# A change to a kernel

A Trainium2 kernel in raw Bass for eight cores. Each change is traced through the code before it is run; then its result is given, and at the end why.

## The inputs

From the reference program:

~~~python
kernel_name = 'mk_seq_postln_d1_jaxref_1024_720e92'
def setup_inputs(seed: int = 0):
    np.random.seed(seed)
    _w = jnp.asarray
    def _L0_attn_setup():
        import jax, jax.numpy as jnp
        import numpy as np
        EPS_LAM = 1e-08
        LN_EPS = 1e-05
        def _linear_recurrence(lam, values):
            B, T, D = values.shape
            a = jnp.broadcast_to(lam[None, None, :], (B, T, D))
            def combine(e1, e2):
                a1, b1 = e1
                a2, b2 = e2
                return (a1 * a2, a2 * b1 + b2)
            _, h = jax.lax.associative_scan(combine, (a, values), axis=1)
            return h
        key = jax.random.key(seed)
        ks = jax.random.split(key, 8)
        B, T, D = (8, 8192, 1024)
        x = jax.random.normal(ks[0], (B, T, D), dtype=jnp.float32)
        log_lambda_raw = jax.random.normal(ks[1], (D,), dtype=jnp.float32) * 0.5 - 1.0
        Wb = jax.random.normal(ks[2], (D, D), dtype=jnp.float32) / np.sqrt(D)
        bb = jnp.zeros((D,), dtype=jnp.float32)
        Wc = jax.random.normal(ks[3], (D, D), dtype=jnp.float32) / np.sqrt(D)
        bc = jnp.zeros((D,), dtype=jnp.float32)
        gamma = jnp.ones((D,), dtype=jnp.float32)
        beta = jnp.zeros((D,), dtype=jnp.float32)
        return {'x': x, 'log_lambda_raw': log_lambda_raw, 'Wb': Wb, 'bb': bb, 'Wc': Wc, 'bc': bc, 'gamma': gamma, 'beta': beta}
    _L0_attn_in = _L0_attn_setup()
    def _L0_ffn_setup():
        import jax, jax.numpy as jnp
        import numpy as np
        INT8_MAX = 127.0
        def _absmax_scale(x, axes):
            amax = jnp.max(jnp.abs(x), axis=axes, keepdims=True)
            return jnp.maximum(amax, 1e-12) / INT8_MAX
        key = jax.random.key(seed)
        k1, k2 = jax.random.split(key)
        lhs = jax.random.normal(k1, (4, 8192, 1024), dtype=jnp.float32)
        rhs = jax.random.normal(k2, (1024, 1024), dtype=jnp.float32)
        return {'lhs': lhs, 'rhs': rhs}
    _L0_ffn_in = _L0_ffn_setup()
    _d = {
        "L0_attn_x": _L0_attn_in["x"],
        "L0_attn_log_lambda_raw": _L0_attn_in["log_lambda_raw"],
        "L0_attn_Wb": _L0_attn_in["Wb"],
        "L0_attn_bb": _L0_attn_in["bb"],
        "L0_attn_Wc": _L0_attn_in["Wc"],
        "L0_attn_bc": _L0_attn_in["bc"],
        "L0_attn_gamma": _L0_attn_in["gamma"],
        "L0_attn_beta": _L0_attn_in["beta"],
        "L0_ffn_rhs": _L0_ffn_in["rhs"],
    }
    _x0 = _d["L0_attn_x"]
    _d["L0_attn_x"] = jax.random.normal(jax.random.fold_in(jax.random.key(seed), 1), (8, 8192, 1024), dtype=_x0.dtype)
    del _x0
    return _d
~~~

## The kernel

This version passes the check below.

~~~python
import contextlib
import numpy as np
import concourse.bass as bass
import concourse.mybir as mybir
from concourse.bass_utils import run_bass_kernel_spmd
F32 = mybir.dt.float32
BF16 = mybir.dt.bfloat16
AF = mybir.ActivationFunctionType
OP = mybir.AluOpType
AX = mybir.AxisListType
C23 = 12582912.0
C52 = 6755399441055744.0
LN_EPS = 1e-5
D = 1024
NDT = D // 128
CT = 256
def build_nc(T=8192):
    NT = T // 128
    NCH = T // CT
    NH = 2 * NCH
    nc = bass.Bass("TRN2", target_bir_lowering=False)
    xd = nc.dram_tensor("x", [T, D], F32, kind="ExternalInput")
    xTd = nc.dram_tensor("xT", [NH, 128, 4 * CT], F32, kind="ExternalInput")
    wbTd = nc.dram_tensor("wbT", [4, 128, NDT * 256], F32, kind="ExternalInput")
    wcTd = nc.dram_tensor("wcT", [D, D], F32, kind="ExternalInput")
    rhsTd = nc.dram_tensor("rhsT", [D, D], F32, kind="ExternalInput")
    lrd = nc.dram_tensor("lraw", [128, NDT], F32, kind="ExternalInput")
    bbd = nc.dram_tensor("bb", [128, NDT], F32, kind="ExternalInput")
    bcd = nc.dram_tensor("bc", [D], F32, kind="ExternalInput")
    gad = nc.dram_tensor("gamma", [D], F32, kind="ExternalInput")
    bed = nc.dram_tensor("beta", [D], F32, kind="ExternalInput")
    yd = nc.dram_tensor("y", [T, D], F32, kind="ExternalOutput")
    with contextlib.ExitStack() as stk:
        E = stk.enter_context
        def sbt(name, shape, dt=F32):
            return E(nc.sbuf_tensor(name, shape, dt))
        def sems(names):
            return [E(nc.semaphore(n)) for n in names.split()]
        wbh = sbt("wbh", [128, NDT * D], BF16)
        wbl = sbt("wbl", [128, NDT * D], BF16)
        wsh = sbt("wsh", [128, 7 * 4 * 512], BF16)
        wsl = sbt("wsl", [128, 7 * 4 * 512], BF16)
        qrs = sbt("qrs", [128, NDT * D], BF16)
        gam = sbt("gam", [128, D])
        bet = sbt("bet", [128, D])
        bcr = sbt("bcr", [128, D])
        csr = sbt("csr", [128, D])
        XT = [sbt(f"XT{i}", [128, 4 * CT]) for i in range(2)]
        xh = sbt("xh", [128, NDT * CT], BF16)
        xl = sbt("xl", [128, NDT * CT], BF16)
        gS = sbt("gS", [128, NDT * CT])
        car = sbt("car", [128, NDT])
        Sb = [sbt(f"Sb{i}", [128, 512]) for i in range(2)]
        ah = sbt("ah", [128, 7 * 512], BF16)
        al = sbt("al", [128, 7 * 512], BF16)
        pool = sbt("pool", [128, 8 * D])
        qb = [sbt(f"qb{i}", [128, D], BF16) for i in range(2)]
        qT = [sbt(f"qT{i}", [128, D], BF16) for i in range(2)]
        junk = sbt("junk", [128, D], BF16)
        idf = sbt("idf", [128, 128])
        small = sbt("small", [128, 64])
        stats = [sbt(f"stats{p}", [128, 32]) for p in range(4)]
        def pl(i, n=1):
            return pool[:, i * D:(i + n) * D]
        X = [pl(0), pl(1)]
        Z = [pl(2), pl(3), pl(4), pl(5)]
        Tb, Aq = pl(6), pl(7)
        def xrow(i):
            return X[i % 2] if i < NT - 2 else XT[i % 2][:]
        def zt(i):
            return Z[i % 4] if i < NT - 2 else (xh, xl)[i % 2][:].bitcast(F32)
        ST = [pl(2 * n, 2) for n in range(4)]
        RS = [csr[:], Z[2], Z[3], Tb, Aq, csr[:], Z[2], Z[3]]
        WT = [qrs[:].bitcast(F32)[:, i * 2048:(i + 1) * 2048] for i in range(2)]
        G = gS[:].rearrange("p (k t) -> p k t", k=NDT)
        def gq(tile, half):
            return G[:, half * 4:half * 4 + 4, tile * 128:tile * 128 + 128]
        def blocks(t):
            return t.rearrange("p (k t) -> p k t", k=4)
        def piece(w, r):
            return blocks(w[:, r * 512:(r + 1) * 512])
        PSRC = [gq(0, 0), blocks(Sb[0][:]), gq(0, 1), blocks(Sb[1][:]), gq(0, 1), gq(1, 0), gq(1, 1)]
        WP = [2, 4, 0, 5, 1, 3, 6]
        def wcomb(w, m, k):
            return w[:, (m * 4 + k) * 512:(m * 4 + k + 1) * 512]
        def wcombs(w, m0, m1, k):
            return w[:].rearrange("p (m k f) -> p m k f", m=7, k=4)[:, m0:m1, k, :]
        def col(o, w=1):
            return small[:, o:o + w]
        lamc, omc, bbc, nbb, csc, ics = (col(8 * j, 8) for j in range(6))
        wS, wN, cxc, i127, eps, ncx = (col(48 + j) for j in range(6))
        u12 = col(56, 4)
        SCI = {nm: j for j, nm in enumerate(
            ("szn0", "szn1", "mu1", "be1", "sq1", "va1", "rs1", "sr1", "mu2", "be2", "sq2", "va2", "rs2",
             "nm2", "am", "sro", "ivs", "sr2", "mu3", "be3", "sq3", "va3", "rs3", "nm3"))}
        def sc(i, nm):
            o = SCI[nm]
            return stats[i % 4][:, o:o + 1]
        ps1 = [E(nc.psum_tensor(f"psa{i}", [128, 512], F32)) for i in range(3)]
        ps2 = [E(nc.psum_tensor(f"psb{i}", [128, 512], F32)) for i in range(3)]
        ps3 = [E(nc.psum_tensor(f"psc{i}", [128, 512], F32)) for i in range(2)]
        ld_lam, ld_bb, ld_g, ld_be, ld_bc = sems("ld_lam ld_bb ld_g ld_be ld_bc")
        ld_wb = sems("ld_wb0 ld_wb1 ld_wb2 ld_wb3 ld_wb4")
        ld_wc = sems("ld_wc0 ld_wc1 ld_wc2 ld_wc3")
        ld_r = sems("ld_r0 ld_r1 ld_r2 ld_r3 ld_r4 ld_r5 ld_r6 ld_r7")
        ld_xT = sems("ld_xT0 ld_xT1")
        ld_x = sems("ld_x0 ld_x1")
        st_y = sems("st_y0 st_y1 st_y2 st_y3")
        g_iota, v_id, v_set, a_lam, v_om, a_wh, v_wl = sems("g_iota v_id v_set a_lam v_om a_wh v_wl")
        a_sc, v_T, a_cr, a_cs, v_cr, v_cs2 = sems("a_sc v_T a_cr a_cs v_cr v_cs2")
        a_bb, p_bc, v_bc = sems("a_bb p_bc v_bc")
        v_mx, v_cs, a_rA, a_rq, p_cs, a_csr = sems("v_mx v_cs a_rA a_rq p_cs a_csr")
        ld_rT = sems("ld_rT0 ld_rT1")
        a_xh, g_xl, p_m1, v_scan, v_car, v_S, a_ph, g_pl = sems("a_xh g_xl p_m1 v_scan v_car v_S a_ph g_pl")
        g_xc, g_xb, p_m2, v_z, v_s1, v_t, a_s1, v_r1 = sems("g_xc g_xb p_m2 v_z v_s1 v_t a_s1 v_r1")
        v_s2, a_s2, a_nm2, a_n2, v_am, a_A, v_q = sems("v_s2 a_s2 a_nm2 a_n2 v_am a_A v_q")
        ld_qT = sems("ld_qT0 ld_qT1")
        p_m3, v_t3, v_r2, v_s3, a_s3, a_nm3, a_y = sems("p_m3 v_t3 v_r2 v_s3 a_s3 a_nm3 a_y")
        def quarter(w, n, k0=0, k1=NDT):
            return w[:].rearrange("p (k f) -> p k f", k=NDT)[:, k0:k1, n * 256:(n + 1) * 256]
        def stq(n, k0=0, k1=NDT):
            return ST[n].rearrange("p (k f) -> p k f", k=NDT)[:, k0:k1, :]
        with nc.Block() as blk:
            @blk.sync
            def _(e):
                def load_xT(m):
                    if m >= 2:
                        e.wait_ge(a_xh, m - 1)
                        e.wait_ge(g_xl, m - 1)
                    e.dma_start(XT[m % 2][:], xTd.ap()[m]).then_inc(ld_xT[m % 2], 16)
                def load_x(i):
                    if i >= NT - 2:
                        e.wait_ge(a_xh, i + 1)
                        e.wait_ge(g_xl, i + 1)
                        e.wait_ge(g_xc, i - 1)
                    elif i >= 2:
                        e.wait_ge(v_r1, i - 1)
                    else:
                        wc_gone(0)
                    e.dma_start(xrow(i), bass.AP(xd, i * 128 * D, [[D, 128], [1, D]])).then_inc(ld_x[i % 2], 16)
                def load_wc(n):
                    e.wait_ge(v_wl, n + 1)
                    e.dma_start(ST[n].rearrange("p (k f) -> p k f", k=2),
                                bass.AP(wcTd, n * 128 * D, [[D, 128], [512 * D, 2], [1, D]])).then_inc(ld_wc[n], 16)
                def wc_gone(n):
                    e.wait_ge(a_cr, 2 * n + 2)
                    e.wait_ge(v_T, 4 * n + 4)
                    e.wait_ge(v_cr, 2 * n + 2)
                def load_r(j):
                    if 1 <= j < 5:
                        wc_gone(2 + (j - 1) // 2)
                    elif j >= 5:
                        e.wait_ge(a_rq, j - 4)
                    e.dma_start(RS[j], bass.AP(rhsTd, j * 128 * D, [[D, 128], [1, D]])).then_inc(ld_r[j], 16)
                def turn_r(j):
                    if j == 0:
                        e.wait_ge(a_cs, 4)
                        e.wait_ge(v_cs2, 4)
                    e.wait_ge(a_rq, j + 1)
                    e.dma_start_transpose(qrs[:].rearrange("p (k f) -> p k f", k=NDT)[:, :, j * 128:(j + 1) * 128],
                                          qT[j % 2][:]).then_inc(ld_rT[j % 2], 16)
                def turn_q(i):
                    if i >= 2:
                        e.wait_ge(p_m3, 2 * (i - 2) + 2)
                    else:
                        e.wait_ge(ld_rT[i], 64)
                    e.wait_ge(v_q, i + 1)
                    e.dma_start_transpose(qT[i % 2][:].rearrange("p (k f) -> p k f", k=NDT),
                                          qb[i % 2][:]).then_inc(ld_qT[i % 2], 16)
                def store_y(i):
                    e.wait_ge(a_y, i + 1)
                    e.dma_start(bass.AP(yd, i * 128 * D, [[D, 128], [1, D]]), zt(i)).then_inc(st_y[i % 4], 16)
                load_xT(0)
                e.dma_start(ST[0][:, 0:1024], wbTd.ap()[0, :, 0:1024]).then_inc(ld_wb[0], 16)
                e.dma_start(ST[0][:, 1024:2048], wbTd.ap()[0, :, 1024:2048]).then_inc(ld_wb[4], 16)
                load_xT(1)
                for n in range(1, 4):
                    e.dma_start(ST[n], wbTd.ap()[n]).then_inc(ld_wb[n], 16)
                load_xT(2)
                load_xT(3)
                for n in range(4):
                    load_wc(n)
                load_r(0)
                load_xT(4)
                load_xT(5)
                e.dma_start(bcr[:], bass.AP(bcd, 0, [[0, 128], [1, D]])).then_inc(ld_bc, 16)
                load_x(0)
                e.dma_start(bet[:], bass.AP(bed, 0, [[0, 128], [1, D]])).then_inc(ld_be, 16)
                load_x(1)
                load_r(1)
                load_r(2)
                load_r(3)
                load_r(4)
                e.dma_start(gam[:], bass.AP(gad, 0, [[0, 128], [1, D]])).then_inc(ld_g, 16)
                for j in range(3):
                    turn_r(j)
                    load_r(5 + j)
                turn_r(3)
                turn_r(4)
                for c in range(NCH - 1):
                    load_x(2 * c + 2)
                    if c == NCH - 2:
                        load_x(NT - 1)
                    if c == 0:
                        turn_r(5)
                    if c + 3 < NCH:
                        load_xT(2 * c + 6)
                    if c == 0:
                        turn_r(6)
                    if c + 3 < NCH:
                        load_xT(2 * c + 7)
                    if c == 0:
                        turn_r(7)
                    if c:
                        store_y(2 * c - 2)
                    turn_q(2 * c)
                    if c:
                        store_y(2 * c - 1)
                    if c < NCH - 2:
                        load_x(2 * c + 3)
                    turn_q(2 * c + 1)
                turn_q(NT - 2)
                store_y(NT - 4)
                turn_q(NT - 1)
                for i in range(NT - 3, NT):
                    store_y(i)
                for r in range(4):
                    e.wait_ge(st_y[r], 16 * (NT // 4))
            @blk.gpsimd
            def _(e):
                e.iota(idf[:], [[1, 128]], channel_multiplier=0,
                       allow_small_or_imprecise_dtypes=True).then_inc(g_iota, 1)
                e.iota(junk[:, 0:128], [[0, 128]], channel_multiplier=1,
                       allow_small_or_imprecise_dtypes=True).then_inc(g_iota, 1)
                def x_lo(m):
                    c, h = m // 2, m % 2
                    e.wait_ge(a_xh, m + 1)
                    if c >= 2:
                        e.wait_ge(p_m1, 4 * c)
                    hi, lo = (ah, al) if c == 0 else (xh, xl)
                    e.tensor_tensor(lo[:, h * 1024:(h + 1) * 1024], XT[m % 2][:],
                                    hi[:, h * 1024:(h + 1) * 1024], OP.subtract).then_inc(g_xl, 1)
                def g_lo(c, r):
                    e.wait_ge(a_ph, 7 * c + r + 1)
                    e.tensor_tensor(piece(al, r), PSRC[r], piece(ah, r), OP.subtract).then_inc(g_pl, 1)
                def x_bc(i):
                    e.wait_ge(ld_x[i % 2], 16 * (i // 2 + 1))
                    if i < 2:
                        e.wait_ge(a_cr, 4)
                        e.wait_ge(v_T, 8)
                        e.wait_ge(v_cr, 4)
                        e.wait_ge(v_bc, 2)
                    elif i < 4:
                        e.wait_ge(a_rq, i + 5)
                    if i >= NT - 2:
                        e.wait_ge(p_m1, 4 * NCH)
                    elif i >= 4:
                        e.wait_ge(st_y[i % 4], 16 * (i // 4))
                    e.tensor_tensor(zt(i), xrow(i), bcr[:], OP.add).then_inc(g_xc, 1)
                def x_beta(i):
                    e.wait_ge(g_xc, i + 1)
                    if i == 0:
                        e.wait_ge(ld_be, 16)
                    e.tensor_tensor(xrow(i), xrow(i), bet[:], OP.add).then_inc(g_xb, 1)
                for m in range(4):
                    x_lo(m)
                for r in range(7):
                    g_lo(0, r)
                x_bc(0)
                x_bc(1)
                x_beta(0)
                x_beta(1)
                for c in range(NCH - 1):
                    for r in range(3):
                        g_lo(c + 1, r)
                    if c + 2 < NCH:
                        x_lo(2 * c + 4)
                    g_lo(c + 1, 3)
                    g_lo(c + 1, 4)
                    if c + 2 < NCH:
                        x_lo(2 * c + 5)
                    g_lo(c + 1, 5)
                    g_lo(c + 1, 6)
                    for i in (2 * c + 2, 2 * c + 3):
                        x_bc(i)
                        x_beta(i)
            @blk.tensor
            def _(e):
                def mm1(c, g):
                    n = 4 * c + g
                    b = n % 3
                    hi, lo = (ah, al) if c == 0 else (xh, xl)
                    if g == 0:
                        e.wait_ge(a_xh, 2 * c + 1)
                    if n >= 3:
                        e.wait_ge(v_scan, 2 * (n - 3) + 2)
                    idx = 0
                    for t, (wt, xt) in enumerate(((wbh, hi), (wbl, hi), (wbh, lo))):
                        if t == 1 and c == 0:
                            e.wait_ge(v_wl, g + 1)
                        if t == 2 and g == 0:
                            e.wait_ge(g_xl, 2 * c + 2)
                        for kk in range(NDT):
                            if t == 0 and kk % 4 == 0 and c == 0:
                                e.wait_ge(a_wh, 1 + kk // 4 if g == 0 else g + 2)
                            if t == 0 and kk == 4 and g == 0:
                                e.wait_ge(a_xh, 2 * c + 2)
                            for jo in range(2):
                                j = 2 * g + jo
                                ins = e.matmul(ps1[b][:, jo * CT:(jo + 1) * CT],
                                               wt[:, kk * D + j * 128: kk * D + (j + 1) * 128],
                                               xt[:, kk * CT:(kk + 1) * CT],
                                               start=(idx == 0), stop=(idx == 47))
                                idx += 1
                    ins.then_inc(p_m1, 1)
                def bias_row(h):
                    idx = 0
                    for u, m, us in (((qT[0], 2, 2), (qT[1], 0, 4)), ((qT[0], 3, 2), (junk, 1, 6)))[h]:
                        e.wait_ge(a_bb, 4 * us)
                        for t, (uo, wt) in enumerate(((0, wsh), (512, wsh), (0, wsl))):
                            for kk in range(4):
                                if m == 2 and t == 0:
                                    e.wait_ge(a_cr, 2 * kk + 2)
                                if m == 2 and t == 2:
                                    e.wait_ge(v_cr, 2 * kk + 1)
                                if m == 0 and t == 2:
                                    e.wait_ge(v_cr, 2 * kk + 2)
                                if m == 3 and t == 0:
                                    e.wait_ge(a_cs, kk + 1)
                                if m == 3 and t == 2:
                                    e.wait_ge(v_cs2, kk + 1)
                                ins = e.matmul(ps3[h][:], u[:, uo + kk * 128:uo + (kk + 1) * 128],
                                               wcomb(wt, m, kk), start=(idx == 0), stop=(idx == 23))
                                idx += 1
                    ins.then_inc(p_bc, 1)
                def scale_row():
                    e.wait_ge(v_cs, 16)
                    e.wait_ge(v_bc, 2)
                    e.wait_ge(v_id, 1)
                    for j in range(NDT):
                        ins = e.transpose(ps3[j // 4][:, (j % 4) * 128:(j % 4 + 1) * 128],
                                          csc[:, j:j + 1].broadcast_to([128, 128]), idf[:])
                    ins.then_inc(p_cs, 1)
                def prod(c, r):
                    bank = ps2[(0, 1, 2, 0, 1, 0, 2)[r]]
                    if c or r >= 3:
                        e.wait_ge(v_z, 8 * c + (-1, -3, 0, 1, 2, 4, 3)[r])
                    e.wait_ge(a_ph, 7 * c + r + 1)
                    idx = 0
                    for t, (gt, wt) in enumerate(((ah, wsh), (ah, wsl), (al, wsh))):
                        if t == 2:
                            e.wait_ge(g_pl, 7 * c + r + 1)
                        for kk in range(4):
                            ins = e.matmul(bank[:], gt[:, r * 512 + kk * 128:r * 512 + (kk + 1) * 128],
                                           wcomb(wt, WP[r], kk),
                                           start=(idx == 0 and r in (0, 1, 2, 6)),
                                           stop=(idx == 11), skip_group_check=True)
                            idx += 1
                    ins.then_inc(p_m2, 1)
                def mm3(i, h, ps=ps3):
                    if i == 0:
                        e.wait_ge(a_csr, h + 1)
                        e.wait_ge(ld_rT[0], 64)
                        e.wait_ge(ld_rT[1], 64)
                    elif i == NT - 3:
                        e.wait_ge(v_scan, 8 * NCH)
                    elif i > NT - 3:
                        e.wait_ge(v_t3, 2 * (i - 2) + h + 1)
                    else:
                        e.wait_ge(v_t3, 2 * (i - 1) + h + 1)
                    e.wait_ge(ld_qT[i % 2], 16 * (i // 2 + 1))
                    for kk in range(NDT):
                        ins = e.matmul(ps[h][:], qT[i % 2][:, kk * 128:(kk + 1) * 128],
                                       qrs[:, kk * D + h * 512: kk * D + (h + 1) * 512],
                                       start=(kk == 0), stop=(kk == NDT - 1))
                    ins.then_inc(p_m3, 1)
                for g in range(4):
                    mm1(0, g)
                for g in range(3):
                    mm1(1, g)
                bias_row(0)
                prod(0, 0)
                bias_row(1)
                for c in range(NCH - 1):
                    if c:
                        mm1(c + 1, 3)
                        prod(c, 0)
                    prod(c, 1)
                    prod(c, 2)
                    if c == 0:
                        mm1(1, 3)
                    if c:
                        mm3(2 * c - 2, 0)
                        mm3(2 * c - 2, 1)
                    prod(c, 3)
                    prod(c, 4)
                    if c:
                        mm3(2 * c - 1, 0)
                        mm3(2 * c - 1, 1)
                    prod(c, 5)
                    prod(c, 6)
                    if c + 2 < NCH:
                        mm1(c + 2, 0)
                        mm1(c + 2, 1)
                        if c == 0:
                            scale_row()
                        mm1(c + 2, 2)
                for r in range(7):
                    prod(NCH - 1, r)
                for i in range(NT - 4, NT):
                    mm3(i, 0, ps1 if i % 2 else ps3)
                    mm3(i, 1, ps1 if i % 2 else ps3)
            @blk.vector
            def _(e):
                def w_lo(n):
                    e.wait_ge(a_wh, n + 2)
                    e.tensor_tensor(quarter(wbl, n), stq(n), quarter(wbh, n), OP.subtract).then_inc(v_wl, 1)
                def wc_sums(n):
                    b, t, om = ST[n], WT[n % 2], omc[:, n:n + 1]
                    e.wait_ge(a_sc, n + 1)
                    if n >= 2:
                        e.wait_ge(a_cs, n - 1)
                        e.wait_ge(v_cs2, n - 1)
                    e.scalar_tensor_tensor(t[:, 0:512], b[:, 512:1024], om, b[:, 1536:2048],
                                           OP.mult, OP.subtract).then_inc(v_T, 1)
                    e.wait_ge(v_T, 4 * n + 1)
                    e.scalar_tensor_tensor(t[:, 1024:1536], b[:, 0:512], om, t[:, 0:512],
                                           OP.mult, OP.subtract).then_inc(v_T, 1)
                    e.wait_ge(v_T, 4 * n + 2)
                    e.tensor_tensor(t[:, 512:1024], b[:, 1536:2048], t[:, 1024:1536], OP.subtract).then_inc(v_T, 1)
                    e.tensor_tensor(t[:, 1536:2048], b[:, 1024:1536], t[:, 1024:1536], OP.subtract).then_inc(v_T, 1)
                def wc_lo_raw(n):
                    e.wait_ge(a_cr, 2 * n + 2)
                    e.scalar_tensor_tensor(wcomb(wsl, 2, n), ST[n][:, 0:512], omc[:, n:n + 1], wcomb(wsh, 2, n),
                                           OP.mult, OP.subtract).then_inc(v_cr, 1)
                    e.tensor_tensor(wcombs(wsl, 0, 2, n), ST[n][:, D:2 * D].rearrange("p (m f) -> p m f", m=2),
                                    wcombs(wsh, 0, 2, n), OP.subtract).then_inc(v_cr, 1)
                def wc_lo_sum(n):
                    e.wait_ge(a_cs, n + 1)
                    e.wait_ge(v_T, 4 * n + 4)
                    e.tensor_tensor(wcombs(wsl, 3, 7, n), WT[n % 2].rearrange("p (m f) -> p m f", m=4),
                                    wcombs(wsh, 3, 7, n), OP.subtract).then_inc(v_cs2, 1)
                def bc_add(h):
                    e.wait_ge(p_bc, h + 1)
                    if h == 0:
                        e.wait_ge(ld_bc, 16)
                    e.tensor_tensor(bcr[:, h * 512:(h + 1) * 512], ps3[h][:],
                                    bcr[:, h * 512:(h + 1) * 512], OP.add).then_inc(v_bc, 1)
                def rhs_max(j):
                    e.wait_ge(ld_r[j], 16)
                    e.tensor_reduce(csc[:, j:j + 1], RS[j], AX.X, OP.max,
                                    apply_absolute_value=True).then_inc(v_mx, 1)
                    e.wait_ge(v_mx, j + 1)
                    e.tensor_scalar(csc[:, j:j + 1], csc[:, j:j + 1], 1e-12, i127, OP.max, OP.mult).then_inc(v_cs, 1)
                    e.wait_ge(v_cs, 2 * j + 1)
                    e.reciprocal(ics[:, j:j + 1], csc[:, j:j + 1]).then_inc(v_cs, 1)
                def scan(n):
                    c, g = n // 4, n % 4
                    e.wait_ge(p_m1, n + 1)
                    if c:
                        e.wait_ge(a_ph, 7 * c - 1 + g // 2)
                        e.wait_ge(g_pl, 7 * c - 1 + g // 2)
                        e.wait_ge(v_car, c)
                    for jo in range(2):
                        j = 2 * g + jo
                        e.tensor_tensor_scan(gS[:, j * CT:(j + 1) * CT],
                                             lamc[:, j:j + 1].broadcast_to([128, CT]),
                                             ps1[n % 3][:, jo * CT:(jo + 1) * CT],
                                             car[:, j:j + 1] if c else nbb[:, j:j + 1],
                                             OP.mult, OP.add).then_inc(v_scan, 1)
                def carry(c):
                    e.wait_ge(v_scan, 8 * c + 8)
                    e.tensor_copy(car[:].unsqueeze(2), G[:, :, CT - 1:CT]).then_inc(v_car, 1)
                def sum1(c):
                    e.wait_ge(v_scan, 8 * c + 8)
                    e.tensor_tensor(blocks(Sb[0][:]), gq(1, 0), gq(1, 1), OP.add).then_inc(v_S, 1)
                def sum2(c):
                    e.wait_ge(v_S, 4 * c + 1)
                    e.tensor_tensor(blocks(Sb[1][:]), blocks(Sb[0][:]), gq(0, 0), OP.subtract).then_inc(v_S, 1)
                    e.wait_ge(v_car, c + 1)
                    e.tensor_tensor(gq(1, 0), gq(1, 0), gq(0, 0), OP.subtract).then_inc(v_S, 1)
                def sum4(c):
                    e.wait_ge(v_S, 4 * c + 2)
                    e.wait_ge(a_ph, 7 * c + 3)
                    e.wait_ge(g_pl, 7 * c + 3)
                    e.tensor_tensor(gq(0, 1), gq(0, 1), blocks(Sb[1][:]), OP.subtract).then_inc(v_S, 1)
                def evac(c, n):
                    r, bank, tile, half = ((0, 0, 0, 0), (1, 1, 1, 1), (2, 2, 0, 0), (3, 0, 0, 1), (4, 1, 0, 1),
                                           (5, 0, 1, 0), (5, 0, 1, 1), (6, 2, 1, 0))[n]
                    i = 2 * c + tile
                    e.wait_ge(p_m2, 7 * c + r + 1)
                    zh = zt(i)[:, half * 512:(half + 1) * 512]
                    if n in (0, 1, 3, 5):
                        e.wait_ge(g_xc, i + 1)
                        e.tensor_tensor(zh, ps2[bank][:], zh, OP.add).then_inc(v_z, 1)
                    else:
                        e.wait_ge(v_z, 8 * c + (0, 0, 1, 0, 4, 0, 2, 6)[n])
                        e.scalar_tensor_tensor(zh, ps2[bank][:], 1.0, zh, OP.mult, OP.add,
                                               accum_out=sc(i, f"szn{half}")).then_inc(v_z, 1)
                def mean_bias(mu, be, vsem, n):
                    e.wait_ge(vsem, n)
                    e.scalar_tensor_tensor(be, mu, mu, eps, OP.mult, OP.subtract, reverse1=True).then_inc(vsem, 1)
                def norm1_t(i):
                    if i == 0:
                        e.wait_ge(a_rq, 4)
                    e.wait_ge(v_z, 8 * (i // 2) + (8 if i % 2 else 5))
                    e.tensor_scalar(sc(i, "mu1"), sc(i, "szn0"), sc(i, "szn1"), -1.0 / D,
                                    OP.add, OP.mult).then_inc(v_s1, 1)
                    mean_bias(sc(i, "mu1"), sc(i, "be1"), v_s1, 2 * i + 1)
                    if i == 0:
                        e.wait_ge(ld_g, 16)
                    e.scalar_tensor_tensor(Tb, zt(i), sc(i, "mu1"), gam[:], OP.add, OP.mult).then_inc(v_t, 1)
                def norm1_r(i):
                    e.wait_ge(v_t, i + 1)
                    e.wait_ge(a_s1, 3 * i + 3)
                    e.wait_ge(g_xb, i + 1)
                    e.scalar_tensor_tensor(zt(i), Tb, sc(i, "rs1"), xrow(i), OP.mult, OP.add,
                                           accum_out=sc(i, "sr1")).then_inc(v_r1, 1)
                    e.wait_ge(v_r1, i + 1)
                    e.tensor_scalar(sc(i, "mu2"), sc(i, "sr1"), -1.0 / D, None, OP.mult).then_inc(v_s2, 1)
                    mean_bias(sc(i, "mu2"), sc(i, "be2"), v_s2, 2 * i + 1)
                def absmax(i):
                    e.wait_ge(a_n2, i + 1)
                    e.tensor_reduce(sc(i, "am"), zt(i), AX.X, OP.max, apply_absolute_value=True).then_inc(v_am, 1)
                    e.wait_ge(v_am, 3 * i + 1)
                    e.tensor_scalar(sc(i, "sro"), sc(i, "am"), 1e-12, i127, OP.max, OP.mult).then_inc(v_am, 1)
                    e.wait_ge(v_am, 3 * i + 2)
                    e.reciprocal(sc(i, "ivs"), sc(i, "sro")).then_inc(v_am, 1)
                def q_round(i):
                    e.wait_ge(a_A, i + 1)
                    if i >= 2:
                        e.wait_ge(ld_qT[i % 2], 16 * (i // 2))
                    e.tensor_scalar(qb[i % 2][:], Aq, cxc, None, OP.subtract).then_inc(v_q, 1)
                def mm3_evac(i, ps=ps3):
                    t = Tb if i < NT - 4 else wbl[:, 0:2 * D].bitcast(F32)
                    if i == NT - 4:
                        e.wait_ge(p_m1, 4 * NCH)
                    for h in range(2):
                        e.wait_ge(p_m3, 2 * i + h + 1)
                        if h == 0:
                            e.wait_ge(v_am, 3 * i + 2)
                            e.wait_ge(a_csr, 2)
                        e.scalar_tensor_tensor(t[:, h * 512:(h + 1) * 512], ps[h][:], sc(i, "sro"),
                                               csr[:, h * 512:(h + 1) * 512], OP.mult, OP.mult).then_inc(v_t3, 1)
                    e.wait_ge(v_t3, 2 * i + 2)
                    e.wait_ge(a_A, i + 1)
                    e.scalar_tensor_tensor(zt(i), t, 1.0, zt(i), OP.mult, OP.add,
                                           accum_out=sc(i, "sr2")).then_inc(v_r2, 1)
                    e.wait_ge(v_r2, i + 1)
                    e.tensor_scalar(sc(i, "mu3"), sc(i, "sr2"), -1.0 / D, None, OP.mult).then_inc(v_s3, 1)
                    mean_bias(sc(i, "mu3"), sc(i, "be3"), v_s3, 2 * i + 1)
                e.memset(wS, 1.0).then_inc(v_set, 1)
                e.memset(i127, 127.0).then_inc(v_set, 1)
                e.memset(eps, LN_EPS).then_inc(v_set, 1)
                e.wait_ge(v_set, 3)
                e.reciprocal(i127, i127).then_inc(v_set, 1)
                e.tensor_scalar(wS, wS, C52, C52, OP.add, OP.subtract).then_inc(v_set, 1)
                e.wait_ge(v_set, 5)
                e.tensor_scalar(wN, wS, -1.0, 1.0, OP.mult, OP.add).then_inc(v_set, 1)
                e.tensor_scalar(cxc, wS, C52, C23, OP.mult, OP.bypass).then_inc(v_set, 1)
                e.wait_ge(v_set, 7)
                e.scalar_tensor_tensor(cxc, wN, C23, cxc, OP.mult, OP.add).then_inc(v_set, 1)
                e.wait_ge(v_set, 8)
                e.tensor_scalar(ncx, cxc, -1.0, None, OP.mult).then_inc(v_set, 1)
                e.wait_ge(g_iota, 2)
                e.tensor_tensor(idf[:], idf[:], junk[:, 0:128], OP.is_equal).then_inc(v_id, 1)
                w_lo(0)
                e.wait_ge(a_lam, 1)
                e.tensor_scalar(omc, lamc, -1.0, 1.0, OP.mult, OP.add).then_inc(v_om, 1)
                w_lo(1)
                e.wait_ge(v_om, 1)
                e.tensor_scalar(ics, omc, 1e-30, None, OP.max).then_inc(v_om, 1)
                e.wait_ge(v_om, 2)
                e.reciprocal(ics, ics).then_inc(v_om, 1)
                e.wait_ge(v_om, 3)
                e.wait_ge(ld_bb, 16)
                e.tensor_tensor(bbc, bbc, ics, OP.mult).then_inc(v_om, 1)
                e.wait_ge(v_om, 4)
                e.tensor_scalar(nbb, bbc, -1.0, None, OP.mult).then_inc(v_om, 1)
                e.wait_ge(v_om, 5)
                e.tensor_tensor(u12, bbc[:, 0:4], bbc[:, 4:8], OP.add).then_inc(v_om, 1)
                w_lo(2)
                e.wait_ge(v_om, 6)
                e.wait_ge(v_id, 1)
                e.wait_ge(v_set, 9)
                scan(0)
                w_lo(3)
                scan(1)
                wc_sums(0)
                scan(2)
                scan(3)
                carry(0)
                sum1(0)
                sum2(0)
                wc_lo_raw(0)
                wc_sums(1)
                sum4(0)
                wc_lo_raw(1)
                wc_lo_raw(2)
                wc_lo_sum(0)
                wc_lo_raw(3)
                scan(4)
                wc_sums(2)
                bc_add(0)
                wc_lo_sum(1)
                wc_sums(3)
                scan(5)
                wc_lo_sum(2)
                scan(6)
                wc_lo_sum(3)
                rhs_max(0)
                scan(7)
                rhs_max(1)
                bc_add(1)
                carry(1)
                sum1(1)
                evac(0, 0)
                sum2(1)
                rhs_max(2)
                evac(0, 1)
                rhs_max(3)
                evac(0, 2)
                rhs_max(4)
                evac(0, 3)
                sum4(1)
                evac(0, 4)
                norm1_t(0)
                norm1_r(0)
                rhs_max(5)
                evac(0, 5)
                evac(0, 6)
                rhs_max(6)
                absmax(0)
                evac(0, 7)
                rhs_max(7)
                norm1_t(1)
                q_round(0)
                norm1_r(1)
                scan(8)
                absmax(1)
                scan(9)
                q_round(1)
                scan(10)
                for c in range(1, NCH - 1):
                    a, b = 2 * c, 2 * c + 1
                    scan(4 * c + 7)
                    carry(c + 1)
                    sum1(c + 1)
                    evac(c, 0)
                    sum2(c + 1)
                    evac(c, 1)
                    evac(c, 2)
                    mm3_evac(a - 2)
                    evac(c, 3)
                    sum4(c + 1)
                    evac(c, 4)
                    norm1_t(a)
                    norm1_r(a)
                    mm3_evac(a - 1)
                    evac(c, 5)
                    evac(c, 6)
                    absmax(a)
                    evac(c, 7)
                    if c + 2 == NCH:
                        break
                    norm1_t(b)
                    q_round(a)
                    norm1_r(b)
                    scan(4 * c + 8)
                    absmax(b)
                    scan(4 * c + 9)
                    q_round(b)
                    scan(4 * c + 10)
                evac(NCH - 1, 0)
                norm1_t(NT - 3)
                q_round(NT - 4)
                evac(NCH - 1, 1)
                norm1_r(NT - 3)
                evac(NCH - 1, 2)
                evac(NCH - 1, 3)
                absmax(NT - 3)
                evac(NCH - 1, 4)
                norm1_t(NT - 2)
                q_round(NT - 3)
                norm1_r(NT - 2)
                evac(NCH - 1, 5)
                evac(NCH - 1, 6)
                evac(NCH - 1, 7)
                absmax(NT - 2)
                norm1_t(NT - 1)
                q_round(NT - 2)
                mm3_evac(NT - 4)
                norm1_r(NT - 1)
                mm3_evac(NT - 3, ps1)
                absmax(NT - 1)
                q_round(NT - 1)
                mm3_evac(NT - 2)
                mm3_evac(NT - 1, ps1)
            @blk.scalar
            def _(e):
                def x_hi(m):
                    c, h = m // 2, m % 2
                    e.wait_ge(ld_xT[m % 2], 16 * (m // 2 + 1))
                    if c >= 2:
                        e.wait_ge(p_m1, 4 * c)
                    hi = ah if c == 0 else xh
                    e.copy(hi[:, h * 1024:(h + 1) * 1024], XT[m % 2][:]).then_inc(a_xh, 1)
                def w_hi(n):
                    if n == 0:
                        for k0 in (0, 4):
                            e.wait_ge(ld_wb[k0], 16)
                            e.copy(quarter(wbh, 0, k0, k0 + 4), stq(0, k0, k0 + 4)).then_inc(a_wh, 1)
                    else:
                        e.wait_ge(ld_wb[n], 16)
                        e.copy(quarter(wbh, n), stq(n)).then_inc(a_wh, 1)
                def wc_scale(n):
                    e.wait_ge(ld_wc[n], 16)
                    if n == 0:
                        e.wait_ge(v_om, 1)
                    e.activation(ST[n][:, D:2 * D], ST[n][:, D:2 * D], AF.Copy,
                                 scale=omc[:, n + 4:n + 5]).then_inc(a_sc, 1)
                def wc_hi_raw(n):
                    e.wait_ge(a_sc, n + 1)
                    e.copy(wcombs(wsh, 0, 2, n), ST[n][:, D:2 * D].rearrange("p (m f) -> p m f", m=2)).then_inc(a_cr, 1)
                    e.activation(wcomb(wsh, 2, n), ST[n][:, 0:512], AF.Copy, scale=omc[:, n:n + 1]).then_inc(a_cr, 1)
                def bb_parts(n):
                    u, dst = ((bbc[:, 0:4], qT[0]), (bbc[:, 4:8], qT[1]), (u12, junk))[n]
                    if n == 0:
                        e.wait_ge(v_om, 6)
                        e.wait_ge(v_id, 1)
                    for j in range(4):
                        e.activation(dst[:, j * 128:(j + 1) * 128], idf[:], AF.Identity,
                                     bias=u[:, j:j + 1], scale=0.0).then_inc(a_bb, 1)
                    for j in range(4):
                        e.wait_ge(a_bb, 8 * n + j + 1)
                        e.activation(dst[:, 512 + j * 128:512 + (j + 1) * 128], dst[:, j * 128:(j + 1) * 128],
                                     AF.Identity, bias=u[:, j:j + 1], scale=-1.0).then_inc(a_bb, 1)
                def wc_hi_sum(n):
                    e.wait_ge(v_T, 4 * n + 4)
                    e.copy(wcombs(wsh, 3, 7, n), WT[n % 2].rearrange("p (m f) -> p m f", m=4)).then_inc(a_cs, 1)
                def g_hi(c, r):
                    if c:
                        e.wait_ge(p_m2, 7 * (c - 1) + r + 1)
                    elif r == 0:
                        e.wait_ge(p_m1, 4)
                    if r == 0:
                        e.wait_ge(v_scan, 8 * c + 4)
                    elif r in (2, 6):
                        e.wait_ge(v_scan, 8 * c + 8)
                    else:
                        e.wait_ge(v_S, 4 * c + {1: 1, 3: 2, 5: 3, 4: 4}[r])
                    e.copy(piece(ah, r), PSRC[r]).then_inc(a_ph, 1)
                def rhs_A(j):
                    e.wait_ge(v_cs, 2 * j + 2)
                    e.activation(RS[j], RS[j], AF.Identity, bias=cxc, scale=ics[:, j:j + 1]).then_inc(a_rA, 1)
                def rhs_q(j):
                    e.wait_ge(a_rA, j + 1)
                    if j < 2:
                        e.wait_ge(p_bc, 2)
                    else:
                        e.wait_ge(ld_rT[j % 2], 16 * (j // 2))
                    e.activation(qT[j % 2][:], RS[j], AF.Identity, bias=ncx, scale=1.0).then_inc(a_rq, 1)
                def rstd(i, t, vsem, asem):
                    sq, be, va, rs = (sc(i, x + t) for x in ("sq", "be", "va", "rs"))
                    e.wait_ge(asem, 3 * i + 1)
                    e.wait_ge(vsem, 2 * i + 2)
                    e.activation(va, sq, AF.Ln, bias=be, scale=1.0 / D).then_inc(asem, 1)
                    e.wait_ge(asem, 3 * i + 2)
                    e.activation(rs, va, AF.Exp, bias=0.0, scale=-0.5).then_inc(asem, 1)
                def norm1(i):
                    e.wait_ge(v_z, 8 * (i // 2) + (8 if i % 2 else 5))
                    e.activation(junk[:], zt(i), AF.Square, accum_out=sc(i, "sq1")).then_inc(a_s1, 1)
                    rstd(i, "1", v_s1, a_s1)
                def norm2(i):
                    e.wait_ge(v_r1, i + 1)
                    e.activation(junk[:], zt(i), AF.Square, accum_out=sc(i, "sq2")).then_inc(a_s2, 1)
                    rstd(i, "2", v_s2, a_s2)
                    e.wait_ge(a_s2, 3 * i + 3)
                    e.activation(sc(i, "nm2"), sc(i, "mu2"), AF.Copy, scale=sc(i, "rs2")).then_inc(a_nm2, 1)
                    e.wait_ge(a_nm2, i + 1)
                    e.activation(zt(i), zt(i), AF.Identity, bias=sc(i, "nm2"),
                                 scale=sc(i, "rs2")).then_inc(a_n2, 1)
                def scale_q(i):
                    e.wait_ge(a_n2, i + 1)
                    e.wait_ge(v_am, 3 * i + 3)
                    if i:
                        e.wait_ge(v_q, i)
                    else:
                        e.wait_ge(a_rq, 5)
                    e.activation(Aq, zt(i), AF.Identity, bias=cxc, scale=sc(i, "ivs")).then_inc(a_A, 1)
                def norm3(i):
                    e.wait_ge(v_r2, i + 1)
                    e.activation(junk[:], zt(i), AF.Square, accum_out=sc(i, "sq3")).then_inc(a_s3, 1)
                    rstd(i, "3", v_s3, a_s3)
                    e.wait_ge(a_s3, 3 * i + 3)
                    e.activation(sc(i, "nm3"), sc(i, "mu3"), AF.Copy, scale=sc(i, "rs3")).then_inc(a_nm3, 1)
                    e.wait_ge(a_nm3, i + 1)
                    e.activation(zt(i), zt(i), AF.Identity, bias=sc(i, "nm3"),
                                 scale=sc(i, "rs3")).then_inc(a_y, 1)
                e.dma_start(lamc, lrd.ap()).then_inc(ld_lam, 16)
                e.dma_start(bbc, bbd.ap()).then_inc(ld_bb, 16)
                x_hi(0)
                e.wait_ge(ld_lam, 16)
                e.activation(lamc, lamc, AF.Sigmoid).then_inc(a_lam, 1)
                w_hi(0)
                x_hi(1)
                w_hi(1)
                w_hi(2)
                x_hi(2)
                w_hi(3)
                x_hi(3)
                wc_scale(0)
                wc_hi_raw(0)
                wc_scale(1)
                wc_hi_sum(0)
                wc_hi_raw(1)
                for r in range(4):
                    g_hi(0, r)
                wc_scale(2)
                wc_hi_raw(2)
                bb_parts(0)
                wc_scale(3)
                wc_hi_raw(3)
                bb_parts(1)
                wc_hi_sum(1)
                for r in range(4, 7):
                    g_hi(0, r)
                bb_parts(2)
                wc_hi_sum(2)
                wc_hi_sum(3)
                rhs_A(0)
                rhs_A(1)
                x_hi(4)
                x_hi(5)
                g_hi(1, 0)
                rhs_q(0)
                g_hi(1, 1)
                rhs_A(2)
                rhs_q(1)
                g_hi(1, 2)
                rhs_A(3)
                rhs_q(2)
                g_hi(1, 3)
                rhs_A(4)
                rhs_q(3)
                norm1(0)
                g_hi(1, 4)
                rhs_q(4)
                norm2(0)
                rhs_A(5)
                g_hi(1, 5)
                rhs_A(6)
                rhs_q(5)
                scale_q(0)
                g_hi(1, 6)
                rhs_A(7)
                rhs_q(6)
                norm1(1)
                rhs_q(7)
                norm2(1)
                scale_q(1)
                e.wait_ge(p_cs, 1)
                e.wait_ge(a_rq, 6)
                for h in range(2):
                    e.copy(csr[:, h * 512:(h + 1) * 512], ps3[h][:]).then_inc(a_csr, 1)
                for c in range(1, NCH - 1):
                    a, b = 2 * c, 2 * c + 1
                    if c + 2 < NCH:
                        x_hi(2 * c + 4)
                        x_hi(2 * c + 5)
                    for r in range(4):
                        g_hi(c + 1, r)
                    norm1(a)
                    norm3(a - 2)
                    g_hi(c + 1, 4)
                    norm2(a)
                    g_hi(c + 1, 5)
                    scale_q(a)
                    g_hi(c + 1, 6)
                    norm1(b)
                    norm3(a - 1)
                    norm2(b)
                    scale_q(b)
                norm1(NT - 2)
                norm2(NT - 2)
                scale_q(NT - 2)
                norm1(NT - 1)
                norm3(NT - 4)
                norm2(NT - 1)
                scale_q(NT - 1)
                for i in range(NT - 3, NT):
                    norm3(i)
    return nc
def kernel(L0_attn_x, L0_attn_log_lambda_raw, L0_attn_Wb, L0_attn_bb,
           L0_attn_Wc, L0_attn_bc, L0_attn_gamma, L0_attn_beta, L0_ffn_rhs):
    B, T, _ = L0_attn_x.shape
    nc = build_nc(T=T)
    nc.finalize()
    def quarters(w):
        return np.ascontiguousarray(np.asarray(w).T.reshape(NDT, 128, 4, 256).transpose(2, 1, 0, 3)).reshape(4, 128, -1)
    def halves(x):
        x = x.reshape(T // CT, CT, 2, 4, 128).transpose(0, 2, 4, 3, 1)
        return np.ascontiguousarray(x).reshape(T // CT * 2, 128, 4 * CT)
    base = {
        "wbT": quarters(L0_attn_Wb),
        "wcT": np.ascontiguousarray(np.asarray(L0_attn_Wc).T),
        "rhsT": np.ascontiguousarray(np.asarray(L0_ffn_rhs).T),
        "lraw": np.ascontiguousarray(np.asarray(L0_attn_log_lambda_raw).reshape(NDT, 128).T),
        "bb": np.ascontiguousarray(np.asarray(L0_attn_bb).reshape(NDT, 128).T),
        "bc": np.ascontiguousarray(np.asarray(L0_attn_bc)),
        "gamma": np.ascontiguousarray(np.asarray(L0_attn_gamma)),
        "beta": np.ascontiguousarray(np.asarray(L0_attn_beta)),
    }
    x = np.asarray(L0_attn_x)
    in_maps = [dict(base, x=np.ascontiguousarray(x[b]), xT=halves(x[b]))
               for b in range(B)]
    res = run_bass_kernel_spmd(nc, in_maps, core_ids=list(range(B)))
    return np.stack([np.asarray(res.results[b]["y"]) for b in range(B)], axis=0)
~~~

## The check

Each version is built for the chip and then run in the instruction-level simulator with its race detector on. The run must end, and the outputs must be finite and agree with the reference within bounds. A version can fail by a data race, a semaphore race, a deadlock, NaN or inf, wrong values, a read of memory that it has not written, or a refusal by the build. The simulator fills memory that was never written with NaN and refuses most reads of bytes that still belong to an earlier tile.

## Change 1, to the kernel above

~~~diff
--- before.py
+++ after.py
@@ -357,6 +357,10 @@
                                            stop=(idx == 11), skip_group_check=True)
                             idx += 1
                     ins.then_inc(p_m2, 1)
+                def fill(n):
+                    e.wait_ge(v_scan, 12)
+                    for _ in range(n):
+                        e.matmul(ps1[2][:], ah[:, 0:128], wsh[:, 0:512], start=True, stop=True)
                 def mm3(i, h, ps=ps3):
                     if i == 0:
                         e.wait_ge(a_csr, h + 1)
@@ -380,6 +384,8 @@
                     mm1(1, g)
                 bias_row(0)
                 prod(0, 0)
+                mm1(1, 3)
+                fill(24)
                 bias_row(1)
                 for c in range(NCH - 1):
                     if c:
@@ -388,7 +394,7 @@
                     prod(c, 1)
                     prod(c, 2)
                     if c == 0:
-                        mm1(1, 3)
+                        fill(18)
                     if c:
                         mm3(2 * c - 2, 0)
                         mm3(2 * c - 2, 1)
~~~

### Trace

1. Hunks.
 - Hunk 1 defines `fill(n)` on TensorE: a wait `v_scan` >= 12, then n matmuls into `ps1[2]` with stationary `ah[:, 0:128]` and moving `wsh[:, 0:512]`, with no increment.
 - Hunk 2 puts `mm1(1, 3)` and `fill(24)` between `prod(0, 0)` and `bias_row(1)`.
 - Hunk 3 replaces `mm1(1, 3)`, after `prod(0, 2)` at c = 0, by `fill(18)`.

2. Moved `mm1(1, 3)`: n = 7, bank 7 % 3 = 1, wait `v_scan` >= 2*(7-3)+2 = 10, which is scan(4), the previous reader of `ps1[1]`. Its inputs `xh`/`xl` were awaited by `mm1(1, 0)` with `a_xh` >= 3 and 4 and `g_xl` >= 4. `x_hi(4)` overwrites `xh` only after `p_m1` >= 8, and this call is the eighth increment. `p_m1` order stays n = 0..7. The move itself closes.

3. Does the early position deadlock? `fill` needs `v_scan` = 12, which is scan(5). VectorE reaches scan(5) through `bc_add(0)` (`p_bc` >= 1, from `bias_row(0)`, earlier on TensorE), `wc_lo_sum(1)` and `wc_sums(3)` (`a_sc`, `a_cs` and `v_cs2` only). scan(4) and scan(5) also need `a_ph` >= 6 and `g_pl` >= 6, from `g_hi(0, 0..5)` and `g_lo(0, 0..5)`, which wait on `p_m1` >= 4, `v_scan` and `v_S`. None of these needs `bias_row(1)`, `prod(0, 1)` or anything behind the fill. `bc_add(1)`, which waits for `bias_row(1)`, lies after scan(7). No cycle.

4. Is bank `ps1[2]` free? Its users around the fills are n = 2, 5, 8. scan(5) reads n = 5 and raises `v_scan` to 12, so the fill starts after that read. The next writer, `mm1(2, 0)` (n = 8), is later on the same engine and starts with `start=True`. The Trainium skill's PSUM page says matmuls complete in program order, so the fill's junk lands before it. scan(8) waits `p_m1` >= 9. The bank is safe; each output is 512 fp32, exactly one bank, and the operands are bf16 in SBUF, which is legal.

5. Is `wsh[:, 0:512]` written? It is `wcomb(wsh, 0, 0)`, from `wc_hi_raw(0)`. `bias_row(0)` waited `a_cr` >= 2 for kk = 0 before this. No later write exists, so this operand closes.

6. Is `ah[:, 0:128]` written, and who writes it next? It lies in `piece(ah, 0)`. `prod(0, 0)` waited `a_ph` >= 1, so `g_hi(0, 0)` has landed; nothing unwritten is read. The next writer is `g_hi(1, 0)`: `e.wait_ge(p_m2, 7 * (c - 1) + r + 1)` gives `p_m2` >= 1, then `v_scan` >= 12, then `e.copy(piece(ah, r), PSRC[r])`. `p_m2` = 1 comes from `prod(0, 0)`, which precedes both fills in TensorE order. So that wait no longer covers the last reader of piece 0.

7. Does some other chain put `g_hi(1, 0)` after `fill(24)`? ScalarE before it runs `rhs_A(1)` (`v_cs` >= 4, behind scan(7), `p_m1` >= 8) and `x_hi(4)` and `x_hi(5)` (`p_m1` >= 8). `p_m1` = 8 is the moved `mm1(1, 3)`, immediately before the fill, and does not cover it. `rhs_q(0)` waits `p_bc` >= 2, which would cover `fill(24)`, but it stands after `g_hi(1, 0)` on ScalarE. So `fill(24)` is unordered against the write.

8. Is `fill(18)` ordered in either direction? Ahead of it TensorE waits only `a_bb` up to 24, `a_cs` and `v_cs2` up to 4, `a_ph` up to 3 and `g_pl` up to 3. `g_hi(1, 0)` makes `a_ph` = 8, so nothing makes the fill wait for it. The write waits for nothing past `p_m1` = 8 and `p_m2` = 1. After the fill, `g_hi(1, 3)` waits `p_m2` >= 4, too late for piece 0. TensorE reading `ah[:, 0:128]` and ScalarE writing `ah[:, 0:512]` have no edge between them.

9. Are values harmed? The fill result is discarded, since `mm1(2, 0)` overwrites it, so the output would stay right. The fault remains an unordered read and write of SBUF.

10. Forecast: bank, weights, accumulation and progress all hold. The `ah` piece 0 read in `fill(24)` and `fill(18)` against `g_hi(1, 0)` has no semaphore between, so the race detector should report a data race in the first chunks.

Verdict before the run: it fails with a data race (chance of passing: 6 in 100).

### Result

The version failed with a data race.

~~~text
RaceCondition: Single-core race (core 0)
WRITE(ah) without proper synchronization with prior op READ(ah) which is PE instruction #444, but this WRITE is only synchronized with PE instructions through #420.
Prior Instruction I-2203 :  PE Matmult out=[dt.float32@psa2_set:[[512, 128], [1, 512]]] in=[dt.bfloat16@wsh_set:[[14336, 128], [1, 512]], dt.bfloat16@ah_set:[[3584, 128], [1, 128]]] start_tensor_calc=True stop_tensor_calc=True tile_size=(128, 128) tile_position=(0, 0) 
Current Instruction I-17282 : ACT TensorCopy out=[dt.bfloat16@ah_set:[[3584, 128], [1, 512]]] in=[dt.float32@gS_set:[[2048, 128], [256, 4], [1, 128]]]  update:S[a_ph]++1
~~~

## Trying a fix

Steps 6 to 8 found this fault: `g_hi(1, 0)` is the ACT WRITE of `ah`. PE instruction #420 ends the moved `mm1(1, 3)`, which `p_m1` = 8 covers; #444 ends `fill(24)`. The filler needs a stationary operand that nobody rewrites; `wbh` serves, keeping both fills in place.

~~~diff
--- before.py
+++ after.py
@@ -361,5 +361,5 @@
                     e.wait_ge(v_scan, 12)
                     for _ in range(n):
-                        e.matmul(ps1[2][:], ah[:, 0:128], wsh[:, 0:512], start=True, stop=True)
+                        e.matmul(ps1[2][:], wbh[:, 0:128], wsh[:, 0:512], start=True, stop=True)
                 def mm3(i, h, ps=ps3):
                     if i == 0:
~~~

Only `w_hi(0)` writes `wbh[:, 0:128]`, and `mm1(0, 0)` waited `a_wh` >= 1 for it earlier on TensorE; only matmuls read it afterwards. Both fills then read constants, so no later writer needs a new wait. Shape, dtype, semaphore counts and space stay the same. The remaining risk is an ordering that the old place of `mm1(1, 3)` supplied silently: `p_m1` = 8 no longer covers `bias_row(1)`, `prod(0, 1)` and `prod(0, 2)`, but their operands appear guarded by `p_bc` and `p_m2`. Chance of passing: 93 in 100.

The patched version passed the check.

The pass confirms that with `wbh[:, 0:128]` no unordered access is left, and that the moved `mm1(1, 3)` and both fills hold. The patch cures the fault, adds no order and gives up nothing; it was not run on a chip. The forecast's "only matmuls read it afterwards" is false: `w_lo(0)` on VectorE also reads those columns, harmlessly, since it writes only `wbl`.

## Why change 1 failed

The deciding rule, from the race detector's message, is that a read must be ordered before a later write of the same bytes by another engine; being ahead of it in the code of one engine does not suffice.

In the kernel before the change `prod(0, 0)` was the last reader of piece 0 before that copy, and its `p_m2` increment protected it.

By the code a chip would not get wrong outputs: the result in `ps1[2]` is discarded, since `mm1(2, 0)` begins with `start=True`, which by the Trainium skill's PSUM page clears the written bits of the whole bank, so the first write to each half overwrites (not run).

The trace in hindsight. Steps 6 and 7 decided it, and both hold.

Step 3 is false in "(`a_sc`, `a_cs` and `v_cs2` only)": `wc_lo_sum(1)` also waits `v_T` >= 8 and `wc_sums(3)` waits `v_T` >= 13 and 14. These counts come from VectorE itself, so the finding of no cycle stands. Step 8's "waits only" holds just for the calls between the two fills: earlier TensorE also waited `a_xh`, `g_xl`, `a_wh`, `v_wl`, `a_cr`, `v_cr` and `v_scan`, and the fill itself waits `v_scan` >= 12. None of these needs `g_hi(1, 0)`, so its finding stands.

The second pair, `fill(18)` against the same copy, is not named by the message and was not run apart; the patched version has no such read. Its pass, with the moved `mm1(1, 3)` and both fills kept, agrees with steps 2 to 4. No step rested on left-out lines.

To carry over. When filler matmuls without an increment are added, check each operand's next writer: it must be ordered, by its own wait, by an earlier wait on its engine or through other engines, after an increment that TensorE gives after the new read on a matmul or a drain, not on a bare trailing nop, or the operand must never be rewritten. A discarded result does not excuse the read before the race detector.
